# A change to a kernel

A Trainium2 kernel in raw Bass. Each change is traced through the code before it is run; then its result is given, and at the end why.

## The inputs

From the reference program:

~~~python
kernel_name = 'mk_perceiver_d1_seqx_r4_6f04aa'
~~~

The reference program's inputs, by name, type and shape:

~~~text
x: float32 [1, 128, 1024]
ctx_4096: float32 [1, 12544, 1024]
L0_xattn_Wq: float32 [1024, 1024]
L0_xattn_Wk: float32 [1024, 256]
L0_xattn_Wv: float32 [1024, 256]
L0_xattn_Wo: float32 [1024, 1024]
L0_attn_Lambda_ri: float32 [64, 2]
L0_attn_p_ri: float32 [64, 2]
L0_attn_q_ri: float32 [64, 2]
L0_attn_Vc_ri: float32 [64, 64, 2]
L0_attn_Ct_ri: float32 [1, 64, 2]
L0_attn_Bp: float32 [64, 1]
L0_attn_D: float32 [1]
L0_attn_log_step: float32 [1]
L0_ffn_weight_quantized: float32 [1024, 1024]
L0_ffn_x_scale: float32 []
L0_ffn_bias: float32 [1024]
~~~

## The kernel

This version passes the check below. Parts that the changes do not touch are left out, as marked.

~~~python
from contextlib import ExitStack
import numpy as np
import concourse.bass as bass
from concourse import mybir
F32 = mybir.dt.float32
F32R = mybir.dt.float32r
ALU = mybir.AluOpType
ACT = mybir.ActivationFunctionType
AX = mybir.AxisListType
P = 128
DIM = 1024
CH = DIM // P
HEADS, KV_HEADS, HD = 32, 8, 32
REP = HEADS // KV_HEADS
KV = KV_HEADS * HD
SK = 12544
BLK = 256
TPB = BLK // P
NB = SK // BLK
UA = 2
UB = 2
PEELED = 6
STATES = 64
QMAX = 127.0
ROUND = 1.5 * 2.0 ** 23
SCALE = HD ** -0.5
FILLS = CH // 2
ROWS_B = 3 * HD + 2
assert NB * BLK == SK and (NB - PEELED - 1) % UA == 0 and (NB - 1) % UB == 0 and PEELED % UA == 0
PIECES = [[(0, 2, 0), (2, 2, 1), (4, 1, 2), (5, 2, 0), (7, 2, 1), (9, 1, 2), (10, 2, 0), (12, 2, 1), (14, 1, 2),
# ... lines 31 to 33 left out
NP = len(PIECES[0])
AHEAD = 3
SLOTS = TPB * KV_HEADS
DVE_RUNS = [[(0, 2), (2, 2), (4, 2), (8, 2), (10, 2), (12, 2)],
            [(0, 2), (2, 3), (5, 3), (8, 2), (10, 3), (13, 3)]]
NR = len(DVE_RUNS[0])
PE_SLOTS = [6, 7, 14, 15]
def piece_of(slot, odd):
    return next(k for k, (first, n, _) in enumerate(PIECES[odd]) if first <= slot < first + n)
def run_of(slot, odd):
    return max(k for k, (first, _) in enumerate(DVE_RUNS[odd]) if first <= slot)
def since_last_use(k, odd):
    both = [p[2] for p in PIECES[1 - odd]] + [p[2] for p in PIECES[odd]]
    at = NP + k
    return next(d for d in range(1, at + 1) if both[at - d] == both[at])
def build(nc, x, ctxt, wq, wk, wv, wo, lam, p_ri, q_ri, vc, ct, bp, dskip, log_step, wf, x_scale, bias,
          trig_lines, trig_parts, out):
    kt_dram = nc.dram_tensor("kt_dram", (NB, 2, 2, P, BLK), F32, kind="Internal").ap()
    v_dram = nc.dram_tensor("v_dram", (NB, P, TPB * KV), F32, kind="Internal").ap()
    kpad = nc.dram_tensor("kpad", (P + DIM,), F32, kind="Internal")
    with ExitStack() as top:
        def on(stack, name, shape, dt=F32):
            return stack.enter_context(nc.sbuf_tensor(name, shape, dt))
        def bank(stack, name, cols):
            return stack.enter_context(nc.psum_tensor(name, [P, cols], F32))
        def sem(name):
            return top.enter_context(nc.semaphore(name))
        xs = on(top, "xs", [P, DIM])
        hn = on(top, "hn", [P, DIM])
        qstack = on(top, "qstack", [P, HEADS * P], F32R)
# ... lines 64 to 107 left out
        with ExitStack() as sa:
            wkv_hi = on(sa, "wkv_hi", [P, CH, 2 * KV], F32R)
            wkv_lo = on(sa, "wkv_lo", [P, CH, 2 * KV], F32R)
            wkv = on(sa, "wkv", [P, CH, 2 * KV])
            cin = [on(sa, f"cin{i}", [P, TPB, DIM]) for i in range(2)]
            k_hi = [on(sa, f"k_hi{i}", [P, 2, BLK], F32R) for i in range(2)]
            k_lo = [on(sa, f"k_lo{i}", [P, 2, BLK], F32R) for i in range(2)]
            v_out = [on(sa, f"v_out{i}", [P, TPB * KV]) for i in range(2)]
            qbd = on(sa, "qbd", [P, 2, 4, REP * P], F32R)
            mxb = [on(sa, f"mxb{i}", [P, HEADS]) for i in range(2)]
            c_hi = [on(sa, f"c_hi{i}", [P, CH, BLK], F32R) for i in range(2)]
            c_lo = [on(sa, f"c_lo{i}", [P, CH, BLK], F32R) for i in range(2)]
            tps = [bank(sa, f"tps{i}", 512) for i in range(2)]
            kps = bank(sa, "kps", 512)
            vps = bank(sa, "vps", 512)
            sps = [bank(sa, f"sps{i}", 1024) for i in range(2)]
        with ExitStack() as sb:
            prob = on(sb, "prob", [P, SLOTS * 512])
            lacc = on(sb, "lacc", [P, KV_HEADS * 512])
            wos = on(sb, "wos", [P, 2, REP, DIM])
            wfs = on(sb, "wfs", [P, CH, DIM])
            lpart = on(sb, "lpart", [P, 512])
            po = bank(sb, "po", 1024)
            sc = [bank(sb, "sc0", 1024), bank(sb, "sc1", 1024), bank(sb, "sc2", 512)]
            lps = bank(sb, "lps", 512)
        d_x, d_wq, d_small, d_lines = sem("d_x"), sem("d_wq"), sem("d_small"), sem("d_lines")
        d_wkv = [sem(f"d_wkv{i}") for i in range(4)]
        d_ctx = [sem(f"d_ctx{i}") for i in range(2)]
        d_ko = [sem(f"d_ko{i}") for i in range(2)]
        d_vo = [sem(f"d_vo{i}") for i in range(2)]
        d_kv = [sem(f"d_kv{i}") for i in range(UB)]
        d_m, d_z, d_kp, d_g, d_out = sem("d_m"), sem("d_z"), sem("d_kp"), sem("d_g"), sem("d_out")
        d_wo, d_wf, d_fin = sem("d_wo"), sem("d_wf"), sem("d_fin")
        identity, consts = sem("identity"), sem("consts")
        norm_chain = sem("norm_chain")
        var_ready, std_ready = sem("var_ready"), sem("std_ready")
        pool_chain = sem("pool_chain")
        w_hi_done, w_lo_done = sem("w_hi_done"), sem("w_lo_done")
        h_ready, hT_filled, hT_ready = sem("h_ready"), sem("hT_filled"), sem("hT_ready")
        q_filled, q_hi_done, qbd_zero, qbd_done, q_done = (sem("q_filled"), sem("q_hi_done"), sem("qbd_zero"),
                                                          sem("qbd_done"), sem("q_done"))
        t_filled, c_hi_done, c_lo_done = sem("t_filled"), sem("c_hi_done"), sem("c_lo_done")
        k_filled, k_hi_done, k_lo_done = sem("k_filled"), sem("k_hi_done"), sem("k_lo_done")
# ... lines 151 to 161 left out
        l_filled, attn_done, tail_mm, tail_v, tail_a = (sem("l_filled"), sem("attn_done"), sem("tail_mm"),
                                                        sem("tail_v"), sem("tail_a"))
        def block_ctx(b):
            return ctxt[0].rearrange("(b p t) d -> b p t d", p=P, t=TPB)[b]
        def weight_part(t, s):
            return t[:, 4 * (s % 2):4 * (s % 2) + 4, KV * (s // 2):KV * (s // 2) + KV]
        def sweep_a_loop(eng, step):
            with eng.Fori(0, (NB - PEELED - 1) // UA) as i:
                for j in range(UA):
                    step(i * UA + (PEELED + j), i + PEELED // UA, j)
        ONE_BEHIND = [[(-1, g)] for g in range(8)]
        NONE = [[] for _ in range(8)]
        TWO_BLOCKS = [[(-2, 2 * g), (-2, 2 * g + 1)] for g in range(4)] + [[(-1, 2 * g), (-1, 2 * g + 1)] for g in range(4)]
        CATCH_UP = [[(-1, 2 * g), (-1, 2 * g + 1)] for g in range(4)] + [[(0, 2 * g), (0, 2 * g + 1)] for g in range(4)]
        FILL_AFTER = {1: 0, 3: 1, 4: 2, 6: 3}
        block = top.enter_context(nc.Block())
        @block.sync
        def _(sp):
            sp.dma_start(xs[:, :], x[0]).then_inc(d_x, 16)
            for b in range(2):
                sp.dma_start(cin[b][:, :, :], block_ctx(b)).then_inc(d_ctx[b], 16)
            sp.wait_ge(w_lo_done, 4)
            sp.dma_start(wkv[:, :, :], wq.rearrange("(c p) n -> p c n", p=P)[:, :, DIM // 2:]).then_inc(d_wq, 16)
            sp.wait_ge(consts, 1)
            sp.dma_start(kpad.ap()[0:P].rearrange("(a n) -> a n", a=1), zrow[:, :]).then_inc(d_z, 16)
            def store(b, par):
                sp.wait_ge(k_lo_done, b + 1)
                sp.dma_start(kt_dram[b, 0].rearrange("h p t -> p h t"), k_hi[par][:, :, :].bitcast(F32))\
                  .then_inc(d_ko[par], 16)
                sp.dma_start(kt_dram[b, 1].rearrange("h p t -> p h t"), k_lo[par][:, :, :].bitcast(F32))\
                  .then_inc(d_ko[par], 16)
                sp.wait_ge(v_done, b + 1)
                sp.dma_start(v_dram[b], v_out[par][:, :]).then_inc(d_vo[par], 16)
            def step(b, turn, par):
                sp.wait_ge(t_filled, FILLS * (b + 1))
                sp.dma_start(cin[par][:, :, :], block_ctx(b + 2)).then_inc(d_ctx[par], 16)
                store(b, par)
            def load_kv(b, par):
                for r, part in enumerate((0, 1, 0)):
                    sp.dma_start(kst[par][HD * r:HD * r + HD, :, :].bitcast(F32),
                                 kt_dram[b, part].rearrange("h (g d) t -> d (h g) t", d=HD)).then_inc(d_kv[par], 16)
                sp.dma_start(vst[par][:, :, :], v_dram[b].rearrange("p (t n) -> p t n", t=TPB)).then_inc(d_kv[par], 16)
            for b in range(PEELED):
                step(b, b // UA, b % UA)
            with sp.Fori(0, (NB - PEELED - 3) // UA) as i:
                for j in range(UA):
                    step(i * UA + (PEELED + j), None, j)
            step(NB - 3, None, 0)
            store(NB - 2, 1)
            sp.wait_ge(kst_ones, UB)
            for par in range(2):
# ... lines 213 to 218 left out
            for part in range(2):
                r = 3 * HD + part
                sp.dma_start(qstack[r:r + 1, :].bitcast(F32), mneg[:, part, :].bitcast(F32)).then_inc(d_m, 16)
            sp.wait_ge(d_ko[0], 32 * ((NB + 1) // 2))
            sp.wait_ge(d_vo[0], 16 * ((NB + 1) // 2))
            for r in range(4):
                for a in range(2):
                    sp.dma_start(wos[HD * r:HD * r + HD, a, :, :],
                                 wo.rearrange("(a r h d) n -> a r d h n", a=2, r=4, h=REP)[a, r]).then_inc(d_wo, 16)
            sp.dma_start(wfs[:, :, :], wf.rearrange("(c p) n -> p c n", p=P)).then_inc(d_wf, 16)
            sp.dma_start(biasb[:, :], bias.partition_broadcast(P)).then_inc(d_fin, 16)
# ... lines 230 to 232 left out
            sp.wait_ge(d_kp, 16)
            sp.dma_start(gt[:, :], bass.AP(tensor=kpad, offset=1, ap=[[1, P], [1, DIM]])).then_inc(d_g, 16)
            with sp.Fori(0, (NB - 1) // UB - 1) as i:
                for j in range(UB):
# ... lines 237 to 241 left out
            sp.wait_ge(tail_v, TV_OUT)
            sp.dma_start(out[0], hn[:, :]).then_inc(d_out, 16)
            sp.wait_ge(d_out, 16)
        @block.gpsimd
        def _(pool):
            links = [0]
            def link(ins):
                links[0] += 1
                ins.then_inc(pool_chain, 1)
                pool.wait_ge(pool_chain, links[0])
# ... lines 252 to 266 left out
            pool.dma_start(parts[:, :], trig_parts).then_inc(d_lines, 16)
            pool.memset(qbd[:, :, :, :].bitcast(F32), 0.0).then_inc(qbd_zero, 1)
            pool.memset(ones[:, :], 1.0).then_inc(consts, 1)
            pool.memset(warm[:, :], 1.0).then_inc(consts, 1)
            TT, TS, STT = pool.tensor_tensor, pool.tensor_scalar, pool.scalar_tensor_tensor
# ... lines 272 to 295 left out
            def xs_(t, ri):
                return bass.AP(tensor=t, offset=ri, ap=[[4, STATES], [2, 2], [0, 2]])
            def ys_(t, ri):
                return bass.AP(tensor=t, offset=ri, ap=[[4, STATES], [0, 2], [2, 2]])
            def k22(ap):
                return ap.rearrange("p (a b) -> p a b", a=2)
# ... lines 302 to 309 left out
            link(pool.tensor_copy(v2a, v1i))
            TS(v2b, v1r, -1.0, None, ALU.mult).then_inc(s4_w, 1)
            pool.wait_ge(cau_copied, 1)
            br, bn = parts[:, 0:8], parts[:, 8:16]
            def g(n, w=8):
                return g1[:, n, 0:w]
            def k_of(k, ri):
                return cau[:, :, 4 * ri + k]
            def cmul(xr, xi, yr, yi, outr, outi, conj_y=False):
                link(TT(g(10), xr, yr, ALU.mult))
                link(TT(g(11), xi, yi, ALU.mult))
                link(TT(outr, g(10), g(11), ALU.add if conj_y else ALU.subtract))
                link(TT(g(10), xi, yr, ALU.mult))
                link(TT(g(11), xr, yi, ALU.mult))
                link(TT(outi, g(10), g(11), ALU.subtract if conj_y else ALU.add))
# ... lines 325 to 337 left out
            def at_(n):
                return bass.AP(tensor=g1, offset=16 * n, ap=[[192, P], [0, 8], [1, 8]])
# ... lines 340 to 349 left out
            TT(be2[:, :, :, 0:1], be[:, :, :, 0:1], be[:, :, :, 1:2], ALU.add).then_inc(s4_b, 1)
            pool.wait_ge(q_filled, 1)
            pool.wait_ge(s4_b, 1)
            for n, t in enumerate(kst):
                pool.memset(t[3 * HD:, :, :].bitcast(F32), 1.0).then_inc(kst_ones, 1)
                pool.wait_ge(kst_ones, n + 1)
        @block.scalar
        def _(act):
            for n, w in enumerate((wk, wv)):
                for half in range(2):
                    cs = slice(half * CH // 2, (half + 1) * CH // 2)
                    act.dma_start(wkv[:, cs, KV * n:KV * n + KV], w.rearrange("(c p) n -> p c n", p=P)[:, cs, :])\
                       .then_inc(d_wkv[2 * n + half], 16)
            act.dma_start(wqs[:, :, :], wq.rearrange("(c p) n -> p c n", p=P)[:, :, 0:DIM // 2]).then_inc(d_wq, 16)
            def square_root(n):
                act.wait_ge(var_ready, n)
                act.activation(rstd[:, :], rstd[:, :], ACT.Sqrt).then_inc(std_ready, 1)
            def fill_hi(b, f, par):
                act.wait_ge(t_filled, FILLS * b + f + 1)
                act.activation(c_hi[par][:, 2 * f:2 * f + 2, :].rearrange("p c t -> p (c t)"), tps[f % 2][:, :],
                               ACT.Copy).then_inc(c_hi_done, 1)
            square_root(1)
            fill_hi(0, 0, 0)
            fill_hi(0, 1, 0)
            act.wait_ge(hT_filled, 1)
            act.activation(hT[:, :, :].rearrange("p c t -> p (c t)"), sps[1][:, :], ACT.Copy).then_inc(hT_ready, 1)
            for s in range(4):
                act.wait_ge(d_wkv[s], 16)
                act.activation(weight_part(wkv_hi, s), weight_part(wkv, s), ACT.Copy).then_inc(w_hi_done, 1)
                if s < 2:
                    fill_hi(0, 2 + s, 0)
            act.wait_ge(d_small, 16 * 9)
            act.activation(s4e[:, 0:1], s4n[:, 3:4], ACT.Exp, scale=-1.0).then_inc(step_exp, 1)
            def step(b, turn, par, last=False):
                nxt = 1 - par
                if not last:
                    fill_hi(b + 1, 0, nxt)
                    fill_hi(b + 1, 1, nxt)
                act.wait_ge(k_filled, b + 1)
                if not (isinstance(b, int) and b < 2):
                    act.wait_ge(s_filled, (b - 1) * KV_HEADS)
                    act.wait_ge(d_ko[par], 32 * turn)
                act.activation(k_hi[par][:, :, :].rearrange("p h t -> p (h t)"), kps[:, :], ACT.Copy)\
                   .then_inc(k_hi_done, 1)
                if not last:
                    fill_hi(b + 1, 2, nxt)
                    fill_hi(b + 1, 3, nxt)
                act.wait_ge(v_filled, b + 1)
                if not (isinstance(b, int) and b < 2):
                    act.wait_ge(d_vo[par], 16 * turn)
                act.activation(v_out[par][:, :], vps[:, :], ACT.Copy).then_inc(v_done, 1)
            step(0, 0, 0)
            act.wait_ge(q_filled, 1)
            for rows in range(2):
                for r in range(REP):
                    act.activation(
                        qstack[HD * rows:HD * rows + HD, :].rearrange("d (g r q) -> d g r q", g=KV_HEADS, r=REP)[:, :, r, :],
                        sps[0][HD * r:HD * r + HD, :].rearrange("d (g q) -> d g q", g=KV_HEADS),
                        ACT.Copy).then_inc(q_hi_done, 1)
            for b in range(1, PEELED):
                step(b, b // UA, b % UA)
            sweep_a_loop(act, step)
            step(NB - 1, (NB - 1) // UA, 0, last=True)
            act.wait_ge(ker_filled, 1)
            act.activation(ksb[:, :], kps[:, 0:8], ACT.Copy).then_inc(ker_done, 1)
            def exps(b, odd, first=False):
                for k, (slot, n, buf) in enumerate(PIECES[odd]):
                    act.wait_ge(sc_filled, b * NP + (k + 1))
                    if not first:
                        last = slot + n - 1
                        on_pe = odd and any(slot <= s <= last for s in PE_SLOTS)
                        act.wait_ge(pv_done, b * 4 + (0 if on_pe else last // 4 + 1 - 4))
                        act.wait_ge(sum_done, b * NR + (run_of(last, 1 - odd) + 1 - NR))
                    act.activation(prob[:, 512 * slot:512 * (slot + n)], sc[buf][:, 0:512 * n], ACT.Exp, scale=SCALE)\
                       .then_inc(exp_done, 1)
            exps(0, 0, first=True)
            with act.Fori(0, (NB - 1) // UB) as i:
                for j in range(UB):
                    exps(i * UB + (1 + j), (1 + j) % 2)
            act.wait_ge(pv_done, 4 * NB)
            act.activation(lpart[2 * HD:, :], lps[0:2 * HD, :], ACT.Copy).then_inc(lps_moved, 1)
            act.wait_ge(consts, 3)
            act.activation(warm[:, :], warm[:, :], ACT.Sqrt)
            for n, need in ((1, 2), (2, 4)):
                square_root(n + 1)
                act.wait_ge(tail_mm, need)
                act.activation(aT[:, :, :].rearrange("p c t -> p (c t)"), sc[1][:, :], ACT.Copy).then_inc(tail_a, 1)
        @block.tensor
        def _(pe):
            def fill(b, f, turn, par):
                if f == 0:
                    pe.wait_ge(d_ctx[par], 16 * (turn + 1))
                if not (isinstance(b, int) and b == 0 and f < 2):
                    pe.wait_ge(c_lo_done, b * FILLS + (f - 1))
                for c in range(2):
                    for t in range(TPB):
                        last = pe.transpose(tps[f % 2][:, BLK * c + P * t:BLK * c + P * t + P],
                                            cin[par][:, t, P * (2 * f + c):P * (2 * f + c + 1)], ident[:, :])
                last.then_inc(t_filled, 1)
            def proj(b, seg, par):
                if seg == 0 and not (isinstance(b, int) and b == 0):
                    pe.wait_ge(k_lo_done, b)
                if seg == 4 and not (isinstance(b, int) and b == 0):
                    pe.wait_ge(v_done, b)
                if seg < 2:
                    pe.wait_ge(c_lo_done, b * FILLS + 2 * (seg + 1))
                if isinstance(b, int) and b == 0 and seg in (0, 1, 4, 5):
                    pe.wait_ge(w_lo_done, 2 * (seg // 4) + seg % 2 + 1)
                half = (seg // 2) % 2
                for c in range(4 * (seg % 2), 4 * (seg % 2) + 4):
                    if seg < 4:
                        cols = slice(P * half, P * half + P)
                        dst = kps[:, BLK * half:BLK * half + BLK]
                        ops = [(wkv_hi[:, c, cols], c_hi[par][:, c, :]), (wkv_hi[:, c, cols], c_lo[par][:, c, :]),
                               (wkv_lo[:, c, cols], c_hi[par][:, c, :])]
                    else:
                        rows = slice(P * half, P * half + P)
                        dst = vps[:, KV * half:KV * half + KV]
                        ops = [(c_hi[par][:, c, rows], wkv_hi[:, c, KV:]), (c_hi[par][:, c, rows], wkv_lo[:, c, KV:]),
                               (c_lo[par][:, c, rows], wkv_hi[:, c, KV:])]
                    for n, (stationary, moving) in enumerate(ops):
                        last = pe.matmul(dst, stationary, moving, start=(c == 0 and n == 0), stop=(c == CH - 1 and n == 2))
                if seg == 3:
                    last.then_inc(k_filled, 1)
                if seg == 7:
                    last.then_inc(v_filled, 1)
            def score(b, g, par, early=False):
                if g == 0:
                    pe.wait_ge(k_hi_done, b + 1)
                if not (early and g < 2):
                    pe.wait_ge(s_maxed, b * KV_HEADS + (g - 1))
                for r in range(REP):
                    last = pe.matmul(sps[g % 2][:, BLK * r:BLK * r + BLK], qbd[:, g // 4, g % 4, P * r:P * r + P],
                                     k_hi[par][:, g // 4, :], start=True, stop=True)
                last.then_inc(s_filled, 1)
            def step(b, turn, par, scores=ONE_BEHIND, last=False, after_cau=False):
                nxt = 1 - par
                for seg in range(8):
                    proj(b, seg, par)
                    if after_cau and seg == 1:
                        pe.wait_ge(cau_copied, 1)
                    for back, g in scores[seg]:
                        score(b + back, g, (par + back) % 2, early=isinstance(b, int) and b + back == 0)
                    if not last and seg in FILL_AFTER:
                        fill(b + 1, FILL_AFTER[seg], turn + par, nxt)
            pe.wait_ge(identity, 1)
            fill(0, 0, 0, 0)
            fill(0, 1, 0, 0)
            pe.wait_ge(h_ready, 1)
            for c in range(CH):
                last = pe.transpose(sps[1][:, P * c:P * c + P], hn[:, P * c:P * c + P], ident[:, :])
            last.then_inc(hT_filled, 1)
            fill(0, 2, 0, 0)
            fill(0, 3, 0, 0)
            step(0, 0, 0, scores=NONE)
            pe.wait_ge(hT_ready, 1)
            pe.wait_ge(d_wq, 32)
            for j in range(CH):
                w = (wqs, wkv)[j // 4]
                for c in range(CH):
                    last = pe.matmul(sps[0][:, P * j:P * j + P], w[:, c, P * (j % 4):P * (j % 4) + P], hT[:, c, :],
                                     start=(c == 0), stop=(c == CH - 1))
            last.then_inc(q_filled, 1)
            step(1, 0, 1, scores=NONE)
            pe.wait_ge(qbd_done, 4)
            pe.wait_ge(q_done, 4)
            pe.wait_ge(q_hi_done, 2 * REP)
            step(2, 1, 0, scores=TWO_BLOCKS)
            step(3, 1, 1)
            step(4, 2, 0)
            pe.wait_ge(s4_w, 1)
            pe.wait_ge(s_maxed, 4 * KV_HEADS)
            for a in range(CH):
                for ri in range(2):
                    last = pe.matmul(sps[1][:, 8 * a:8 * a + 8], s4w[:, ri, P * a:P * a + P], s4v[:, ri, :],
                                     start=(ri == 0), stop=(ri == 1))
            last.then_inc(cau_filled, 1)
            step(5, 2, 1, after_cau=True)
            sweep_a_loop(pe, step)
            step(NB - 1, (NB - 1) // UA, 0, scores=CATCH_UP, last=True)
            pe.wait_ge(s4_b, 1)
            pe.wait_ge(k_lo_done, NB)
# ... lines 532 to 537 left out
            pe.transpose(tps[0][0:HEADS, 0:P], mrun[:, :], ident[:, :]).then_inc(mT_filled, 1)
            pe.wait_ge(m_done, 1)
            pe.wait_ge(ker_done, 1)
            pe.wait_ge(v_done, NB)
            pe.wait_ge(consts, 3)
            pe.wait_ge(d_m, 32)
            def piece_scores(b, k, odd, turn, first=False):
                slot, n, buf = PIECES[odd][k]
                if k == 0:
                    pe.wait_ge(d_kv[odd], 64 * (turn + 1))
                if not (first and k < 3):
                    pe.wait_ge(exp_done, b * NP + (k + 1 - since_last_use(k, odd)))
                for m in range(n):
                    t, g = (slot + m) // KV_HEADS, (slot + m) % KV_HEADS
                    last = pe.matmul(sc[buf][:, 512 * m:512 * m + 512], kst[odd][0:ROWS_B, g, P * t:P * t + P],
                                     qstack[0:ROWS_B, 512 * g:512 * g + 512], start=True, stop=True)
                last.then_inc(sc_filled, 1)
            def probs_values(b, quad, odd, first=False, last_block=False):
                pe.wait_ge(exp_done, b * NP + (piece_of(4 * quad + 3, odd) + 1))
                t, half = quad // 2, quad % 2
                flags = {"start": first and t == 0, "stop": last_block and t == TPB - 1, "skip_group_check": True}
                for g4 in range(4):
                    g, at = 4 * half + g4, 512 * (4 * quad + g4)
                    last = pe.matmul(po[HD * g4:HD * g4 + HD, 512 * half:512 * half + 512],
                                     vst[odd][:, t, HD * g:HD * g + HD], prob[:, at:at + 512], **flags)
                if quad == 3 and not odd:
                    for n, slot in enumerate(PE_SLOTS):
                        last = pe.matmul(lps[HD * n:HD * n + HD, :], ones[:, :], prob[:, 512 * slot:512 * slot + 512],
                                         start=first, stop=False, skip_group_check=True)
                last.then_inc(pv_done, 1)
            def step_b(b, odd, turn_next, first=False, last=False):
                for k in range(NP):
                    if k + AHEAD < NP:
                        piece_scores(b, k + AHEAD, odd, None, first=first)
                    elif not last:
                        piece_scores(b + 1, k + AHEAD - NP, 1 - odd, turn_next)
                    for quad in range(4):
                        if piece_of(4 * quad + 3, odd) == k:
                            probs_values(b, quad, odd, first=first, last_block=last)
# ... lines 577 to 625 left out
        def _(dve):
            links, norms = [0], [0]
            def link(ins):
                links[0] += 1
                ins.then_inc(norm_chain, 1)
                dve.wait_ge(norm_chain, links[0])
            def chunks(t, reverse=False):
                v = t[:, :].rearrange("p (c i) -> p c i", c=CH)
                return v[:, :, ::-1] if reverse else v
            def layer_norm(dst, src, reverse=False):
                for k in range(2):
                    last = dve.bn_stats(stats[:, k, :], src[:, 512 * k:512 * k + 512])
                link(last)
                link(dve.bn_aggr(mv[:, :], stats[:, :, :].rearrange("p a b -> p (a b)")))
                norms[0] += 1
                dve.tensor_scalar(rstd[:, :], mv[:, 1:2], 1e-5, None, ALU.add).then_inc(var_ready, 1)
                dve.wait_ge(std_ready, norms[0])
                link(dve.reciprocal(rstd[:, :], rstd[:, :]))
                return dve.tensor_scalar(chunks(dst, reverse), chunks(src), mv[:, 0:1], rstd[:, 0:1], ALU.subtract, ALU.mult)
            dve.memset(mrun[:, :], -3.0e38)
            dve.wait_ge(d_x, 16)
            layer_norm(hn, xs).then_inc(h_ready, 1)
            def fill_lo(b, f, par):
                dve.wait_ge(c_hi_done, b * FILLS + (f + 1))
                dve.tensor_tensor(c_lo[par][:, 2 * f:2 * f + 2, :].rearrange("p c t -> p (c t)"), tps[f % 2][:, :],
                                  c_hi[par][:, 2 * f:2 * f + 2, :].rearrange("p c t -> p (c t)").bitcast(F32),
                                  ALU.subtract).then_inc(c_lo_done, 1)
            fill_lo(0, 0, 0)
            fill_lo(0, 1, 0)
            for s in range(4):
                dve.wait_ge(w_hi_done, s + 1)
                dve.tensor_tensor(weight_part(wkv_lo, s), weight_part(wkv, s), weight_part(wkv_hi, s).bitcast(F32),
                                  ALU.subtract).then_inc(w_lo_done, 1)
                if s < 2:
                    fill_lo(0, 2 + s, 0)
            def quad_max(b, g, par):
                dve.wait_ge(s_filled, b * KV_HEADS + (g + 1))
                dve.tensor_reduce(mxb[par][:, REP * g:REP * g + REP],
                                  sps[g % 2][:, :].rearrange("p (r t) -> p r t", r=REP), AX.X, ALU.max)\
                   .then_inc(s_maxed, 1)
            def running(b, par):
                dve.wait_ge(s_maxed, (b + 1) * KV_HEADS)
                if not (isinstance(b, int) and b == 0):
                    dve.wait_ge(run_maxed, b)
                dve.tensor_tensor(mrun[:, :], mrun[:, :], mxb[par][:, :], ALU.max).then_inc(run_maxed, 1)
            def step(b, turn, par, scores=ONE_BEHIND, last=False, invert=False):
                nxt = 1 - par
                for seg in range(8):
                    if invert and seg % 2:
                        dve.wait_ge(s4_sq, 1)
                        cols = slice(DIM // 8 * (seg - 1), DIM // 8 * (seg + 1))
                        dve.reciprocal(s4m[:, 0, cols], s4m[:, 0, cols]).then_inc(s4_inv, 1)
                    if seg == 4:
                        dve.wait_ge(k_hi_done, b + 1)
                        if not (isinstance(b, int) and b < 2):
                            dve.wait_ge(d_ko[par], 32 * turn)
                        dve.tensor_tensor(k_lo[par][:, :, :].rearrange("p h t -> p (h t)"), kps[:, :],
                                          k_hi[par][:, :, :].rearrange("p h t -> p (h t)").bitcast(F32),
                                          ALU.subtract).then_inc(k_lo_done, 1)
                    for back, g in scores[seg]:
                        quad_max(b + back, g, (par + back) % 2)
                        if g == KV_HEADS - 1:
                            running(b + back, (par + back) % 2)
                    if not last and seg in FILL_AFTER:
                        fill_lo(b + 1, FILL_AFTER[seg], nxt)
            step(0, 0, 0, scores=NONE)
            dve.wait_ge(d_small, 16 * 9)
            link(dve.tensor_tensor(vcb[:, :, :], vcs[:, :, :],
                                   bass.AP(tensor=bps, offset=0, ap=[[STATES, STATES], [1, STATES], [0, 2]]), ALU.mult))
            dve.tensor_reduce(s4y[:, 0:2], vcb[:, :, :].rearrange("p m r -> p r m"), AX.X, ALU.add).then_inc(b_ready, 1)
            link(dve.tensor_scalar(stp[:, :], xsc[:, :], 1e-8, 1.0 / QMAX, ALU.max, ALU.mult))
            link(dve.reciprocal(stp_inv[:, :], stp[:, :]))
            dve.wait_ge(q_hi_done, REP)
            dve.wait_ge(qbd_zero, 1)
            for g4 in range(4):
                dve.tensor_copy(qbd[HD * g4:HD * g4 + HD, :, g4, :],
                                qstack[0:HD, :].rearrange("d (a g n) -> d a g n", a=2, g=4)[:, :, g4, :])\
                   .then_inc(qbd_done, 1)
            def query_lo(r):
                dve.tensor_tensor(
                    qstack[2 * HD:3 * HD, :].rearrange("d (g r q) -> d g r q", g=KV_HEADS, r=REP)[:, :, r, :],
                    sps[0][HD * r:HD * r + HD, :].rearrange("d (g q) -> d g q", g=KV_HEADS),
                    qstack[0:HD, :].bitcast(F32).rearrange("d (g r q) -> d g r q", g=KV_HEADS, r=REP)[:, :, r, :],
                    ALU.subtract).then_inc(q_done, 1)
            step(1, 0, 1, scores=NONE)
            dve.wait_ge(q_hi_done, 2 * REP)
            for r in range(REP):
                query_lo(r)
            step(2, 1, 0, scores=TWO_BLOCKS)
            step(3, 1, 1, invert=True)
            step(4, 2, 0)
            dve.wait_ge(cau_filled, 1)
            dve.tensor_copy(cau[:, :, :].rearrange("p a k -> p (a k)"), sps[1][:, 0:64]).then_inc(cau_copied, 1)
            step(5, 2, 1)
            dve.wait_ge(s4_sq, 2)
            dve.reciprocal(g1[:, 8, 0:8], g1[:, 8, 0:8]).then_inc(s4_inv, 1)
            sweep_a_loop(dve, step)
            step(NB - 1, (NB - 1) // UA, 0, scores=CATCH_UP, last=True)
            dve.wait_ge(mT_filled, 1)
            dve.tensor_scalar(mneg[:, 0, :], tps[0][0:HEADS, 0:P], -1.0, None, ALU.mult).then_inc(m_hi_done, 1)
            dve.wait_ge(m_hi_done, 1)
            dve.scalar_tensor_tensor(out=mneg[:, 1, :], in0=tps[0][0:HEADS, 0:P], scalar=-1.0,
                                     in1=mneg[:, 0, :].bitcast(F32), op0=ALU.mult, op1=ALU.subtract).then_inc(m_done, 1)
            def sums(b, odd, first=False):
                for k, (slot, n) in enumerate(DVE_RUNS[odd]):
                    at = 512 * (slot % KV_HEADS)
                    acc = lacc[:, at:at + 512 * n]
                    new = prob[:, 512 * slot:512 * (slot + n)]
                    dve.wait_ge(exp_done, b * NP + (piece_of(slot + n - 1, odd) + 1))
                    if first and k == 0:
                        dve.memset(lacc[:, 512 * 6:], 0.0).then_inc(lacc_zero, 1)
                    if first and slot < KV_HEADS:
# ... lines 738 to 746 left out
            for half in range(2):
                dve.wait_ge(l_filled, half + 1)
                dve.wait_ge(pv_done, 4 * NB)
                cols = slice(512 * half, 512 * half + 512)
# ... lines 751 to 758 left out
            link(dve.tensor_tensor(xb[:, :], sc[1][:, :], xs[:, :], ALU.add))
            layer_norm(hn, xb, reverse=True).then_inc(tail_v, 1)
            dve.wait_ge(tail_v, TV_U)
            link(dve.scalar_tensor_tensor(out=chunks(xb), in0=chunks(hn, True), scalar=dsk[:, 0:1], in1=chunks(xb),
# ... lines 763 to 767 left out
            link(dve.tensor_scalar(hn[:, :], hn[:, :], ROUND, QMAX, ALU.subtract, ALU.min))
            dve.tensor_scalar(hn[:, :], hn[:, :], -QMAX, stp[:, 0:1], ALU.max, ALU.mult).then_inc(tail_v, 1)
            dve.wait_ge(d_fin, 16)
            link(dve.tensor_tensor(xb[:, :], xb[:, :], biasb[:, :], ALU.add))
            dve.wait_ge(tail_mm, 5)
            dve.tensor_tensor(hn[:, :], po[:, :], xb[:, :], ALU.add).then_inc(tail_v, 1)
TV_U, TV_Q, TV_OUT = 1, 2, 3
NAMES = ['x', 'ctx_4096', 'L0_xattn_Wq', 'L0_xattn_Wk', 'L0_xattn_Wv', 'L0_xattn_Wo', 'L0_attn_Lambda_ri',
         'L0_attn_p_ri', 'L0_attn_q_ri', 'L0_attn_Vc_ri', 'L0_attn_Ct_ri', 'L0_attn_Bp', 'L0_attn_D',
         'L0_attn_log_step', 'L0_ffn_weight_quantized', 'L0_ffn_x_scale', 'L0_ffn_bias']
def trig_tables():
    n = np.arange(DIM)
    c, s = np.cos(2 * np.pi * n / DIM), np.sin(2 * np.pi * n / DIM)
    lines = np.stack([1 - c, 1 + c, s])
    a, pp, r = np.arange(8), np.arange(P), np.arange(8)
    l = P * a[None, :] + pp[:, None]
    tw = 2 * np.pi * l[:, None, :] * r[None, :, None] / DIM
    dft = 2 * np.pi * pp[:, None] * np.arange(P)[None, :] / P
    parts = np.concatenate([1 + c[l], s[l], np.cos(tw).reshape(P, 64), np.sin(tw).reshape(P, 64),
                            2 * np.cos(dft) / DIM, -2 * np.sin(dft) / DIM], axis=1)
    return lines.astype(np.float32), parts.astype(np.float32)
def kernel(**inputs):
# ... lines 790 to 795 left out
    for name, a in given:
        arrays[f"in_{name}"] = a
        args.append(nc.dram_tensor(f"in_{name}", a.shape, mybir.dt.from_np(a.dtype), kind="ExternalInput").ap())
    args.append(nc.dram_tensor("out_0", (1, P, DIM), F32, kind="ExternalOutput").ap())
# ... lines 800 to 803 left out
~~~

## The check

Each version is built for the chip and then run in the instruction-level simulator with its race detector on. The run must end, and the outputs must be finite and agree with the reference within bounds. A version can fail by a data race, a semaphore race, a deadlock, NaN or inf, wrong values, a read of memory that it has not written, or a refusal by the build. The simulator fills memory that was never written with NaN and refuses most reads of bytes that still belong to an earlier tile.

## Change 1, to the kernel above

~~~diff
--- before.py
+++ after.py
@@ -130,12 +130,14 @@
             po = bank(sb, "po", 1024)
             sc = [bank(sb, "sc0", 1024), bank(sb, "sc1", 1024), bank(sb, "sc2", 512)]
             lps = bank(sb, "lps", 512)
+        d_first = sem("d_first")
         d_x, d_wq, d_small, d_lines = sem("d_x"), sem("d_wq"), sem("d_small"), sem("d_lines")
         d_wkv = [sem(f"d_wkv{i}") for i in range(4)]
         d_ctx = [sem(f"d_ctx{i}") for i in range(2)]
         d_ko = [sem(f"d_ko{i}") for i in range(2)]
         d_vo = [sem(f"d_vo{i}") for i in range(2)]
         d_kv = [sem(f"d_kv{i}") for i in range(UB)]
+        d_q = sem("d_q")
         d_m, d_z, d_kp, d_g, d_out = sem("d_m"), sem("d_z"), sem("d_kp"), sem("d_g"), sem("d_out")
         d_wo, d_wf, d_fin = sem("d_wo"), sem("d_wf"), sem("d_fin")
         identity, consts = sem("identity"), sem("consts")
@@ -177,9 +179,11 @@
         block = top.enter_context(nc.Block())
         @block.sync
         def _(sp):
+            half = DIM // 2
+            sp.dma_start(cin[0][:, :, 0:half], block_ctx(0)[:, :, 0:half]).then_inc(d_first, 16)
+            sp.dma_start(cin[0][:, :, half:], block_ctx(0)[:, :, half:]).then_inc(d_ctx[0], 16)
+            sp.dma_start(cin[1][:, :, :], block_ctx(1)).then_inc(d_ctx[1], 16)
             sp.dma_start(xs[:, :], x[0]).then_inc(d_x, 16)
-            for b in range(2):
-                sp.dma_start(cin[b][:, :, :], block_ctx(b)).then_inc(d_ctx[b], 16)
             sp.wait_ge(w_lo_done, 4)
             sp.dma_start(wkv[:, :, :], wq.rearrange("(c p) n -> p c n", p=P)[:, :, DIM // 2:]).then_inc(d_wq, 16)
             sp.wait_ge(consts, 1)
@@ -203,6 +207,9 @@
                 sp.dma_start(vst[par][:, :, :], v_dram[b].rearrange("p (t n) -> p t n", t=TPB)).then_inc(d_kv[par], 16)
             for b in range(PEELED):
                 step(b, b // UA, b % UA)
+                if b == 1:
+                    sp.wait_ge(q_hi_done, REP)
+                    sp.dma_start(qstack[HD:2 * HD, :].bitcast(F32), qstack[0:HD, :].bitcast(F32)).then_inc(d_q, 16)
             with sp.Fori(0, (NB - PEELED - 3) // UA) as i:
                 for j in range(UA):
                     step(i * UA + (PEELED + j), None, j)
@@ -368,19 +375,17 @@
                 act.wait_ge(t_filled, FILLS * b + f + 1)
                 act.activation(c_hi[par][:, 2 * f:2 * f + 2, :].rearrange("p c t -> p (c t)"), tps[f % 2][:, :],
                                ACT.Copy).then_inc(c_hi_done, 1)
-            square_root(1)
             fill_hi(0, 0, 0)
             fill_hi(0, 1, 0)
-            act.wait_ge(hT_filled, 1)
-            act.activation(hT[:, :, :].rearrange("p c t -> p (c t)"), sps[1][:, :], ACT.Copy).then_inc(hT_ready, 1)
             for s in range(4):
                 act.wait_ge(d_wkv[s], 16)
                 act.activation(weight_part(wkv_hi, s), weight_part(wkv, s), ACT.Copy).then_inc(w_hi_done, 1)
                 if s < 2:
                     fill_hi(0, 2 + s, 0)
+            square_root(1)
             act.wait_ge(d_small, 16 * 9)
             act.activation(s4e[:, 0:1], s4n[:, 3:4], ACT.Exp, scale=-1.0).then_inc(step_exp, 1)
-            def step(b, turn, par, last=False):
+            def step(b, turn, par, last=False, queries=False):
                 nxt = 1 - par
                 if not last:
                     fill_hi(b + 1, 0, nxt)
@@ -391,6 +396,9 @@
                     act.wait_ge(d_ko[par], 32 * turn)
                 act.activation(k_hi[par][:, :, :].rearrange("p h t -> p (h t)"), kps[:, :], ACT.Copy)\
                    .then_inc(k_hi_done, 1)
+                if queries:
+                    act.wait_ge(q_filled, 1)
+                    query_hi()
                 if not last:
                     fill_hi(b + 1, 2, nxt)
                     fill_hi(b + 1, 3, nxt)
@@ -398,15 +406,17 @@
                 if not (isinstance(b, int) and b < 2):
                     act.wait_ge(d_vo[par], 16 * turn)
                 act.activation(v_out[par][:, :], vps[:, :], ACT.Copy).then_inc(v_done, 1)
-            step(0, 0, 0)
-            act.wait_ge(q_filled, 1)
-            for rows in range(2):
+            def query_hi():
                 for r in range(REP):
                     act.activation(
-                        qstack[HD * rows:HD * rows + HD, :].rearrange("d (g r q) -> d g r q", g=KV_HEADS, r=REP)[:, :, r, :],
+                        qstack[0:HD, :].rearrange("d (g r q) -> d g r q", g=KV_HEADS, r=REP)[:, :, r, :],
                         sps[0][HD * r:HD * r + HD, :].rearrange("d (g q) -> d g q", g=KV_HEADS),
                         ACT.Copy).then_inc(q_hi_done, 1)
-            for b in range(1, PEELED):
+            step(0, 0, 0)
+            act.wait_ge(hT_filled, 1)
+            act.activation(hT[:, :, :].rearrange("p c t -> p (c t)"), sps[1][:, :], ACT.Copy).then_inc(hT_ready, 1)
+            step(1, 0, 1, queries=True)
+            for b in range(2, PEELED):
                 step(b, b // UA, b % UA)
             sweep_a_loop(act, step)
             step(NB - 1, (NB - 1) // UA, 0, last=True)
@@ -437,7 +447,10 @@
         @block.tensor
         def _(pe):
             def fill(b, f, turn, par):
-                if f == 0:
+                first = isinstance(b, int) and b == 0
+                if first and f == 0:
+                    pe.wait_ge(d_first, 16)
+                if f == 2 * first:
                     pe.wait_ge(d_ctx[par], 16 * (turn + 1))
                 if not (isinstance(b, int) and b == 0 and f < 2):
                     pe.wait_ge(c_lo_done, b * FILLS + (f - 1))
@@ -482,9 +495,11 @@
                     last = pe.matmul(sps[g % 2][:, BLK * r:BLK * r + BLK], qbd[:, g // 4, g % 4, P * r:P * r + P],
                                      k_hi[par][:, g // 4, :], start=True, stop=True)
                 last.then_inc(s_filled, 1)
-            def step(b, turn, par, scores=ONE_BEHIND, last=False, after_cau=False):
+            def step(b, turn, par, scores=ONE_BEHIND, last=False, after_cau=False, queries=False):
                 nxt = 1 - par
                 for seg in range(8):
+                    if queries and seg == 4:
+                        project_queries()
                     proj(b, seg, par)
                     if after_cau and seg == 1:
                         pe.wait_ge(cau_copied, 1)
@@ -492,28 +507,28 @@
                         score(b + back, g, (par + back) % 2, early=isinstance(b, int) and b + back == 0)
                     if not last and seg in FILL_AFTER:
                         fill(b + 1, FILL_AFTER[seg], turn + par, nxt)
+            def project_queries():
+                pe.wait_ge(hT_ready, 1)
+                pe.wait_ge(d_wq, 32)
+                for j in range(CH):
+                    w = (wqs, wkv)[j // 4]
+                    for c in range(CH):
+                        last = pe.matmul(sps[0][:, P * j:P * j + P], w[:, c, P * (j % 4):P * (j % 4) + P], hT[:, c, :],
+                                         start=(c == 0), stop=(c == CH - 1))
+                last.then_inc(q_filled, 1)
             pe.wait_ge(identity, 1)
             fill(0, 0, 0, 0)
             fill(0, 1, 0, 0)
+            fill(0, 2, 0, 0)
+            fill(0, 3, 0, 0)
+            step(0, 0, 0, scores=NONE)
             pe.wait_ge(h_ready, 1)
             for c in range(CH):
                 last = pe.transpose(sps[1][:, P * c:P * c + P], hn[:, P * c:P * c + P], ident[:, :])
             last.then_inc(hT_filled, 1)
-            fill(0, 2, 0, 0)
-            fill(0, 3, 0, 0)
-            step(0, 0, 0, scores=NONE)
-            pe.wait_ge(hT_ready, 1)
-            pe.wait_ge(d_wq, 32)
-            for j in range(CH):
-                w = (wqs, wkv)[j // 4]
-                for c in range(CH):
-                    last = pe.matmul(sps[0][:, P * j:P * j + P], w[:, c, P * (j % 4):P * (j % 4) + P], hT[:, c, :],
-                                     start=(c == 0), stop=(c == CH - 1))
-            last.then_inc(q_filled, 1)
-            step(1, 0, 1, scores=NONE)
+            step(1, 0, 1, scores=NONE, queries=True)
             pe.wait_ge(qbd_done, 4)
             pe.wait_ge(q_done, 4)
-            pe.wait_ge(q_hi_done, 2 * REP)
             step(2, 1, 0, scores=TWO_BLOCKS)
             step(3, 1, 1)
             step(4, 2, 0)
@@ -541,6 +556,7 @@
             pe.wait_ge(v_done, NB)
             pe.wait_ge(consts, 3)
             pe.wait_ge(d_m, 32)
+            pe.wait_ge(d_q, 16)
             def piece_scores(b, k, odd, turn, first=False):
                 slot, n, buf = PIECES[odd][k]
                 if k == 0:
@@ -643,8 +659,6 @@
                 link(dve.reciprocal(rstd[:, :], rstd[:, :]))
                 return dve.tensor_scalar(chunks(dst, reverse), chunks(src), mv[:, 0:1], rstd[:, 0:1], ALU.subtract, ALU.mult)
             dve.memset(mrun[:, :], -3.0e38)
-            dve.wait_ge(d_x, 16)
-            layer_norm(hn, xs).then_inc(h_ready, 1)
             def fill_lo(b, f, par):
                 dve.wait_ge(c_hi_done, b * FILLS + (f + 1))
                 dve.tensor_tensor(c_lo[par][:, 2 * f:2 * f + 2, :].rearrange("p c t -> p (c t)"), tps[f % 2][:, :],
@@ -658,6 +672,8 @@
                                   ALU.subtract).then_inc(w_lo_done, 1)
                 if s < 2:
                     fill_lo(0, 2 + s, 0)
+            dve.wait_ge(d_x, 16)
+            layer_norm(hn, xs).then_inc(h_ready, 1)
             def quad_max(b, g, par):
                 dve.wait_ge(s_filled, b * KV_HEADS + (g + 1))
                 dve.tensor_reduce(mxb[par][:, REP * g:REP * g + REP],
@@ -668,7 +684,7 @@
                 if not (isinstance(b, int) and b == 0):
                     dve.wait_ge(run_maxed, b)
                 dve.tensor_tensor(mrun[:, :], mrun[:, :], mxb[par][:, :], ALU.max).then_inc(run_maxed, 1)
-            def step(b, turn, par, scores=ONE_BEHIND, last=False, invert=False):
+            def step(b, turn, par, scores=ONE_BEHIND, last=False, invert=False, queries=None):
                 nxt = 1 - par
                 for seg in range(8):
                     if invert and seg % 2:
@@ -686,6 +702,8 @@
                         quad_max(b + back, g, (par + back) % 2)
                         if g == KV_HEADS - 1:
                             running(b + back, (par + back) % 2)
+                    if queries and seg == 6:
+                        queries()
                     if not last and seg in FILL_AFTER:
                         fill_lo(b + 1, FILL_AFTER[seg], nxt)
             step(0, 0, 0, scores=NONE)
@@ -695,22 +713,22 @@
             dve.tensor_reduce(s4y[:, 0:2], vcb[:, :, :].rearrange("p m r -> p r m"), AX.X, ALU.add).then_inc(b_ready, 1)
             link(dve.tensor_scalar(stp[:, :], xsc[:, :], 1e-8, 1.0 / QMAX, ALU.max, ALU.mult))
             link(dve.reciprocal(stp_inv[:, :], stp[:, :]))
-            dve.wait_ge(q_hi_done, REP)
-            dve.wait_ge(qbd_zero, 1)
-            for g4 in range(4):
-                dve.tensor_copy(qbd[HD * g4:HD * g4 + HD, :, g4, :],
-                                qstack[0:HD, :].rearrange("d (a g n) -> d a g n", a=2, g=4)[:, :, g4, :])\
-                   .then_inc(qbd_done, 1)
             def query_lo(r):
                 dve.tensor_tensor(
                     qstack[2 * HD:3 * HD, :].rearrange("d (g r q) -> d g r q", g=KV_HEADS, r=REP)[:, :, r, :],
                     sps[0][HD * r:HD * r + HD, :].rearrange("d (g q) -> d g q", g=KV_HEADS),
                     qstack[0:HD, :].bitcast(F32).rearrange("d (g r q) -> d g r q", g=KV_HEADS, r=REP)[:, :, r, :],
                     ALU.subtract).then_inc(q_done, 1)
-            step(1, 0, 1, scores=NONE)
-            dve.wait_ge(q_hi_done, 2 * REP)
-            for r in range(REP):
-                query_lo(r)
+            def queries_ready():
+                dve.wait_ge(q_hi_done, REP)
+                dve.wait_ge(qbd_zero, 1)
+                for g4 in range(4):
+                    dve.tensor_copy(qbd[HD * g4:HD * g4 + HD, :, g4, :],
+                                    qstack[0:HD, :].rearrange("d (a g n) -> d a g n", a=2, g=4)[:, :, g4, :])\
+                       .then_inc(qbd_done, 1)
+                for r in range(REP):
+                    query_lo(r)
+            step(1, 0, 1, scores=NONE, queries=queries_ready)
             step(2, 1, 0, scores=TWO_BLOCKS)
             step(3, 1, 1, invert=True)
             step(4, 2, 0)
~~~

### Trace

1. Hunks in order.
- New semaphores `d_first` and `d_q`.
- SP: block 0 loads into `cin[0]` as two column halves (`d_first`, `d_ctx[0]`), then `cin[1]`, then `xs`.
- SP after `step(1)`: a DMA copies `qstack` rows 0–31 to rows 32–63 (`d_q`).
- ACT: `square_root(1)` moves behind the weight copies; the `hT` copy moves behind `step(0)`; `query_hi` makes 4 copies instead of 8 and sits inside `step(1)`.
- PE: `fill` gets a split wait; the `hn` transposes move behind `step(0)`; the query projection moves into `step(1)` before seg 4; the wait `q_hi_done, 2 * REP` goes; `d_q` is awaited before phase B.
- DVE: `layer_norm` moves behind the weight residues; the `qbd` copies and `query_lo` move into `step(1)` at seg 6.

2. Does the split load cover every read of `cin[0]`? `fill(0,f)` reads columns 256f to 256f+255. f=0 and f=1 read 0–511, the first half, and f=0 waits `d_first` 16. At f=2, `f == 2 * first` is 2 == 2, so `d_ctx[0]` 16 is awaited before columns 512–1023. For b=1 or a loop register, `first` is False, and the test is f == 0, as before. Counts: block 0 gives `d_ctx[0]` 16, block 2 gives 32, and `fill(2,0)` asks for 16*(1+1)=32. The reload of `cin[0]` waits `t_filled` 4, which comes after PE has awaited both halves. So neither a WAW nor a shared count between two DMAs in flight arises; the dedicated `d_first` avoids the two-in-flight hazard that the Trainium skill's DMA page describes.

3. Can the moved layer norm block start-up? DVE does `fill_lo(0,0)`, `fill_lo(0,1)`, residue 0, `fill_lo(0,2)`, residue 1, `fill_lo(0,3)`, residues 2 and 3, then the norm. ACT does the matching `fill_hi` and weight copies in the same order, then `square_root(1)`. PE `fill(0,2)` needs `c_lo_done` 1 and `fill(0,3)` needs 2, both from the first two `fill_lo`. None of these waits on the norm. `var_ready` 1 then meets ACT's wait, and `std_ready` 1 returns. The norm remains the first user of `link`, so its `norm_chain` numbers stand. `d_x` is still awaited before `xs` is read.

4. Step 0 and `hT`. PE `step(0)` needs k and v conversions from ACT and DVE. ACT first finishes the sqrt and the `step_exp` activation (wait `d_small`, a DMA count), then `step(0)`; DVE likewise. PE then waits `h_ready`, given by DVE before its own `step(0)`, and transposes into `sps[1]`. ACT, after its `step(0)`, waits `hT_filled`, copies, and raises `hT_ready`. PE enters `step(1)` without needing `hT_ready` until seg 4. No cycle is formed.

5. Step 1 by hand. PE: seg 0 (`k_lo_done` 1), seg 1, `fill(2,0)`, seg 2, seg 3 raising `k_filled` to 2, `fill(2,1)`, then the projection waiting `hT_ready` 1 and `d_wq` 32, raising `q_filled`, then seg 4 (`v_done` 1), `fill(2,2)`, and on.
ACT: `fill_hi(2,0)`, `fill_hi(2,1)`, `k_filled` 2, `k_hi`, `q_filled`, four `query_hi`, `fill_hi(2,2)`, `fill_hi(2,3)`, `v_filled` 2.
DVE: `fill_lo(2,0)`, `fill_lo(2,1)`, `k_hi_done` 2 and `k_lo`, `fill_lo(2,2)`, at seg 6 `queries()`, `fill_lo(2,3)`.

6. Is there a cycle there? `fill(2,1)` asks `c_lo_done` 8 and `fill(2,2)` asks 9, from `fill_lo(2,0)`. `fill(2,3)` asks 10, from `fill_lo(2,1)`; both precede DVE's query work. DVE `fill_lo(2,2)` needs `c_hi_done` 11, which ACT gives after `query_hi`, itself needing only `q_filled`. DVE's `queries()` then needs `q_hi_done` 4, already earned, and `qbd_zero` from Pool's memset. Before that memset, Pool lines 252–266 are left out, but the printed waits move no Pool dependency ahead of it. `d_wq` 32 comes from ACT's first-issued `wqs` load and SP's `wkv` load after `w_lo_done` 4; both precede any wait of `step(1)`.

7. SP's new wait. In program order `step(1)` loads block 3, then stores block 1, waiting `v_done` 2. ACT raises that after `query_hi`, so `q_hi_done` 4 is already reached. Block 4's load follows, needed only for `fill(4,0)` in PE's `step(3)`. No loop closes on SP.

8. Who writes `qstack` rows 32–63 before they are read? Formerly ACT with rows=1; now the DMA, whose source rows 0–31 are finished at `q_hi_done` 4. DVE also reads those rows then, which is read against read, and `query_lo` writes rows 64–95. The printed reader of rows 32–63 is `piece_scores`, with `qstack[0:ROWS_B, ...]`; PE awaits `d_q` 16 first. Both sides are bitcast to F32, so no cast is asked of SP's queue. Partitions 32–63 lie in dim 0, and the values were already rounded by ACT's F32R write. The full increment of 16 means all landed.

9. Does removing `q_hi_done, 2 * REP` on PE expose `sps[0]`? Score 0 overwrites `sps[0]`, read by ACT's `query_hi` and DVE's `query_lo`. DVE waits `q_hi_done` REP before `query_lo`, and PE waits `q_done` 4. ACT completion therefore precedes PE through DVE. That also keeps ACT and DVE from reading these banks together. With 4 increments only, a surviving wait for 8 would hang; none is printed.

10. Other PSUM. The query matmuls write `sps[0]` while `kps` is being evacuated: separate banks. Each 128-column group in `sps[0]` finishes before the next starts, so a later `start` clearing the bank's bits spoils nothing. Both `kps` groups have ended by the end of seg 3, before the interruption, and seg 4 begins `vps` afterwards. `sps[1]` is next written by `score(0,1)`, after the `hT` copy, since `q_filled` followed `hT_ready`.

11. Later lifetimes. `wqs`, `wkv` and `hT` are now read until later. Pool's `kst` memsets still wait `q_filled` 1, raised on the last projection matmul. Allocation lines 64–107 are left out; whether anything else overlays these buffers is not visible. No printed writer depended on the old early place. `qbd` is read from PE `step(2)` after `qbd_done` 4.

12. Python names: `query_hi` and `project_queries` are defined before the calls that use them; `half` in SP is local. No tensors are added.

13. Weighing: nothing failing was found. The riskiest new access is the DMA into `qstack` rows 32–63, closed by `sp.wait_ge(q_hi_done, REP)` and `pe.wait_ge(d_q, 16)`. The forecast is that the version passes, with a residue of doubt for the unseen allocations.

Verdict before the run: it passes the check (chance of passing: 90 in 100).

### Result

The version passed the check.

## Why change 1 passed

A near version failed with a data race:

~~~text
PsumBankConflict: PSUM bank conflict (core 0): Activation READ(sps0) and the earlier DVE READ(sps0) both use PSUM bank 4, partitions 0-31, and nothing orders them: the earlier instruction is DVE instruction #33 and engine Activation is only synchronized with DVE instructions through #26.
Prior Instruction I-2962 : DVE TensorTensor out=[dt.float32r@qstack_set+262144:[[4096, 32], [512, 8], [1, 128]]] in=[dt.float32@sps0_set:[[1024, 32], [1, 1024]], dt.float32@qstack_set:[[4096, 32], [512, 8], [1, 128]]] op=AluOpType.subtract  update:S[q_done]++1
[cut]
~~~

From that version to this one (the hunks that bear on the fault; one other is left out):

~~~diff
--- before.py
+++ after.py
@@ -207,4 +208,7 @@
             for b in range(PEELED):
                 step(b, b // UA, b % UA)
+                if b == 1:
+                    sp.wait_ge(q_hi_done, REP)
+                    sp.dma_start(qstack[HD:2 * HD, :].bitcast(F32), qstack[0:HD, :].bitcast(F32)).then_inc(d_q, 16)
             with sp.Fori(0, (NB - PEELED - 3) // UA) as i:
                 for j in range(UA):
@@ -395,5 +399,5 @@
                 if queries:
                     act.wait_ge(q_filled, 1)
-                    query_hi(0)
+                    query_hi()
                 if not last:
                     fill_hi(b + 1, 2, nxt)
@@ -403,8 +407,8 @@
                     act.wait_ge(d_vo[par], 16 * turn)
                 act.activation(v_out[par][:, :], vps[:, :], ACT.Copy).then_inc(v_done, 1)
-            def query_hi(rows):
+            def query_hi():
                 for r in range(REP):
                     act.activation(
-                        qstack[HD * rows:HD * rows + HD, :].rearrange("d (g r q) -> d g r q", g=KV_HEADS, r=REP)[:, :, r, :],
+                        qstack[0:HD, :].rearrange("d (g r q) -> d g r q", g=KV_HEADS, r=REP)[:, :, r, :],
                         sps[0][HD * r:HD * r + HD, :].rearrange("d (g q) -> d g q", g=KV_HEADS),
                         ACT.Copy).then_inc(q_hi_done, 1)
@@ -413,5 +417,4 @@
             act.activation(hT[:, :, :].rearrange("p c t -> p (c t)"), sps[1][:, :], ACT.Copy).then_inc(hT_ready, 1)
             step(1, 0, 1, queries=True)
-            query_hi(1)
             for b in range(2, PEELED):
                 step(b, b // UA, b % UA)
@@ -527,5 +530,4 @@
             pe.wait_ge(qbd_done, 4)
             pe.wait_ge(q_done, 4)
-            pe.wait_ge(q_hi_done, 2 * REP)
             step(2, 1, 0, scores=TWO_BLOCKS)
             step(3, 1, 1)
@@ -555,4 +557,5 @@
             pe.wait_ge(consts, 3)
             pe.wait_ge(d_m, 32)
+            pe.wait_ge(d_q, 16)
             def piece_scores(b, k, odd, turn, first=False):
                 slot, n, buf = PIECES[odd][k]
~~~

The tight spot is `sps[0]`, which ACT's `query_hi` and DVE's `query_lo` both read in place. The Trainium skill's PSUM page counts two engines reading one bank and quadrant at once as a collision, read against read included.

This version orders the two. ACT makes only four copies, all in `query_hi()`, and DVE's `dve.wait_ge(q_hi_done, REP)` (REP is 4) stands before `query_lo`. Every ACT read is therefore finished first. PE's `pe.wait_ge(q_done, 4)` then holds back the scores that overwrite the bank.

The near version made four more ACT reads of `sps[0]` in `query_hi(1)`, after `step(1, 0, 1, queries=True)`. DVE still waited for REP only, so nothing ordered those reads against `query_lo`. Its message fits: DVE I-2962 writes `qstack_set+262144`, which is 64 rows of 4096, and reads `sps0` from its start, so it is `query_lo(0)`. The Activation partner is cut off, but is likely the r = 0 copy of `query_hi(1)`, on partitions 0-31.

Here rows 32–63 come from a DMA out of `qstack[0:HD, :]`, which touches no PSUM. `sp.wait_ge(q_hi_done, REP)` orders its source, and `pe.wait_ge(d_q, 16)` its reader. The kernel before the change was protected by `dve.wait_ge(q_hi_done, 2 * REP)`.

On a chip. No chip run of this version is shown, and a pass in the simulator leaves that open.

The trace in hindsight. The forecast was right. Step 9 decided it: `q_hi_done` REP before `query_lo` "keeps ACT and DVE from reading these banks together", exactly what the near version broke. Step 13 instead ranked the `qstack` DMA as riskiest; the run of the near version points to the `sps[0]` reads.

Step 4 has two false wordings. PE's `step(0)` needs no k or v conversion, because `proj` skips the `k_lo_done` and `v_done` waits for block 0; it waits for `c_lo_done` and `w_lo_done`, and the first k and v waits fall in `step(1)`. "DVE likewise" is wrong too, because DVE finishes the norm before its `step(0)` and waits for `d_small` only after it. Neither changes the conclusion that no cycle is formed. One wording in step 6 is also false: "ACT's first-issued `wqs` load". ACT issues four `wkv` loads before it, so it is the fifth; it still precedes every ACT wait. The recounted values hold: `c_lo_done` 8, 9 and 10, `c_hi_done` 11, `d_ctx[0]` 32.

Step 6 rested on left-out Pool lines and step 11 on left-out allocations; the pass settles both doubts for the simulator.

To carry over. When a change splits or moves copies out of a PSUM bank that a second engine also reads, check that the second engine's wait counts every one of those copies, read against read included. Copying from the finished SBUF rows by DMA avoids the bank, given a wait on the source and one on the DMA's full count.
